# A change to a kernel

A Trainium2 kernel in Tile. Each change is traced through the code before it is run; then its result is given, and at the end why.

## The inputs

From the reference program:

~~~python
kernel_name = 'mk_prb_d1_jaxref_r2_cbaa89'
_drawn_inputs = setup_inputs
def setup_inputs(seed: int=0):
    np.random.seed(seed)
    _w = jnp.asarray
    def _L0_attn_setup():
        import jax, jax.numpy as jnp
        import numpy as np
        import math
        D_MODEL = 512
        NUM_HEADS = 16
        D_HEAD = D_MODEL // NUM_HEADS
        N_FREQ = D_HEAD // 2 + 1
        COMPRESSION_RATIO = 0.5
        def _spectral_filter(t, mask):
            tf = jnp.fft.rfft(t, axis=-1)
            tf = tf * mask
            return jnp.fft.irfft(tf, n=t.shape[-1], axis=-1).astype(t.dtype)
        key = jax.random.key(seed)
        k_x, k_qkv, k_out, k_b, k_m = jax.random.split(key, 5)
        B, S = (2, 1024)
        x = jax.random.normal(k_x, (B, S, D_MODEL), dtype=jnp.float32)
        w_qkv = jax.random.normal(k_qkv, (D_MODEL, 3 * D_MODEL), dtype=jnp.float32) / math.sqrt(D_MODEL)
        w_out = jax.random.normal(k_out, (D_MODEL, D_MODEL), dtype=jnp.float32) / math.sqrt(D_MODEL)
        b_out = jax.random.normal(k_b, (D_MODEL,), dtype=jnp.float32) * 0.01
        init_logit = math.log(COMPRESSION_RATIO / (1.0 - COMPRESSION_RATIO))
        mask_logits = init_logit + 0.1 * jax.random.normal(k_m, (N_FREQ,), dtype=jnp.float32)
        return {'x': x, 'w_qkv': w_qkv, 'w_out': w_out, 'b_out': b_out, 'mask_logits': mask_logits}
    _L0_attn_in = _L0_attn_setup()
    def _L0_ffn_setup():
        import jax, jax.numpy as jnp
        import numpy as np
        EXPERT_NUM = 8
        CAPACITY = 100
        key = jax.random.key(seed)
        k1, k2, k3 = jax.random.split(key, 3)
        B, S, H, E = (8, 1024, 512, EXPERT_NUM)
        x = jax.random.normal(k1, (B, S, H), dtype=jnp.float32)
        w_gate = jax.random.normal(k2, (H, E), dtype=jnp.float32) * 0.02
        w_expert = jax.random.normal(k3, (H, H), dtype=jnp.float32) * 0.02
        b_expert = jnp.zeros((H,), dtype=jnp.float32)
        return {'x': x, 'w_gate': w_gate, 'w_expert': w_expert, 'b_expert': b_expert}
    _L0_ffn_in = _L0_ffn_setup()
    _d = {'L0_attn_x': _L0_attn_in['x'], 'L0_attn_w_qkv': _L0_attn_in['w_qkv'], 'L0_attn_w_out': _L0_attn_in['w_out'], 'L0_attn_b_out': _L0_attn_in['b_out'], 'L0_attn_mask_logits': _L0_attn_in['mask_logits'], 'L0_ffn_w_gate': _L0_ffn_in['w_gate'], 'L0_ffn_w_expert': _L0_ffn_in['w_expert'], 'L0_ffn_b_expert': _L0_ffn_in['b_expert']}
    _x0 = _d['L0_attn_x']
    _d['L0_attn_x'] = jax.random.normal(jax.random.fold_in(jax.random.key(seed), 1), (4, 2048, 512), dtype=_x0.dtype)
    del _x0
    return _d
def setup_inputs(seed=0):
    import zlib
    import numpy as np
    out = dict(_drawn_inputs(seed))
    spreads = {'L0_ffn_b_expert': (0.0, 0.8)}
    factors = {'L0_attn_b_out': 6.026, 'L0_attn_mask_logits': 49.429, 'L0_ffn_w_gate': 6.028}
    for name, (base, spread) in spreads.items():
        noise = np.random.default_rng([zlib.crc32(name.encode()), seed]).standard_normal(out[name].shape)
        drawn = base * np.exp(spread * noise) if base else spread * noise
        out[name] = jnp.asarray(drawn.astype(out[name].dtype))
    for name, factor in factors.items():
        out[name] = (out[name] * factor).astype(out[name].dtype)
    return out
~~~

## The kernel

This version passes the check below. Parts that the changes do not touch are left out, as marked.

~~~python
import itertools
import math
from contextlib import ExitStack
from types import SimpleNamespace
import numpy as np
import concourse.bass as bass
import concourse.tile as tile
from concourse import mybir
from concourse._compat import with_exitstack
F32 = mybir.dt.float32
BF16 = mybir.dt.bfloat16
I32 = mybir.dt.int32
AF = mybir.ActivationFunctionType
ALU = mybir.AluOpType
AX = mybir.AxisListType
PSUM = bass.MemoryType.PSUM
DRAM = bass.MemoryType.DRAM
B, S, DM = 4, 2048, 512
H, DH = 16, 32
NF = DH // 2 + 1
E, CAP = 8, 100
P = 128
NT = S // P
NR = DM // P
HG = P // DH
NG = H // HG
QB = 512
NQ = S // QB
TQ = QB // P
SLOTS = E * CAP
ST = -(-SLOTS // P)
NTAB = 4
# ... lines 33 to 38 stand in the diff
def shape_constants():
    d = np.arange(DH)
    angle = 2.0 * np.pi * np.outer(np.arange(NF), d) / DH
    waves = np.concatenate([np.cos(angle), np.sin(angle)])
    waves[[NF, 2 * NF - 1]] = 0.0
    weight = np.full(NF, 2.0 / DH)
    weight[[0, NF - 1]] = 1.0 / DH
    weighted = waves * np.concatenate([weight, weight])[:, None]
    freq = np.stack([np.tile(weighted, (1, P // DH)), np.tile(waves, (1, P // DH))], axis=1)
    i = np.arange(P)
    eye = np.eye(P)
    upto = i[:, None] <= i[None, :]
    same_head = i[:, None] // DH == i[None, :] // DH
    square = np.stack([eye, upto, same_head], axis=1)
    falling = np.broadcast_to(E - np.arange(E), (P, E))
    token = np.arange(NT)[None, :] * P + i[:, None]
    return {
        "c_freq": freq.astype(np.float32),
        "c_square": square.astype(np.float32),
# ... lines 58 to 60 left out
class InOrder:
    def __init__(self, tc, engine):
        self.tc, self.engine = tc, engine
    def __getattr__(self, name):
        act = getattr(self.engine, name)
        def pinned(*args, **kwargs):
            before = len(self.tc.nc.cur_bb.bb.instructions)
            done = act(*args, **kwargs)
            if "dma_start" in name:
                every = self.tc.nc.cur_bb.bb.instructions
                mine = [i for i in every[before:] if i.engine == done.ins.engine and i is not done.ins]
                last = next(i for i in reversed(every[:before]) if i.engine == done.ins.engine)
                for ins in mine:
                    self.tc.add_manual_dep(
                        ins,
                        last.name,
                        mybir.DependencyInfo(mybir.DependencyClass.NoSync, mybir.DependencyReason.DATA),
                        reason="in order",
                    )
                    last = ins
            return self.tc.keep_in_program_order(done)
        return pinned
@with_exitstack
def attention_and_top1_experts(ctx: ExitStack, tc: tile.TileContext, a: dict, out: bass.AP):
# ... lines 85 to 88 left out
    const = ctx.enter_context(tc.tile_pool(name="const", bufs=1))
    rows = a["L0_attn_x"].rearrange("b s d -> (b s) d")
    out_rows = out.rearrange("b s d -> (b s) d")
    dram1 = ctx.enter_context(tc.tile_pool(name="dram1", bufs=1, space=DRAM))
    scratch = ctx.enter_context(tc.tile_pool(name="scratch", bufs=2, space=DRAM))
    psum = ctx.enter_context(tc.tile_pool(name="psum", bufs=1, space=PSUM))
    array = psum.tile([P, 8, QB], F32, name="array")
    turns = itertools.cycle(range(8))
    def bank():
        return array[:, next(turns), :]
    def joined(i, j):
        if j == i + 1:
            return [(slice(0, 2), array[:, i : i + 2, :])]
        return [(slice(0, 1), array[:, i : i + 1, :]), (slice(1, 2), array[:, j : j + 1, :])]
# ... lines 103 to 110 left out
    ident, upto, same_head = (square[:, j, :] for j in range(3))
# ... lines 112 to 115 left out
    power = const.tile([P, NT], F32, name="power")
# ... lines 117 to 119 left out
    seq = ctx.enter_context(tc.tile_pool(name="seq", bufs=1))
    qkv = ctx.enter_context(tc.tile_pool(name="qkv", bufs=2))
    weights = ctx.enter_context(tc.tile_pool(name="weights", bufs=2))
    chunks = ctx.enter_context(tc.tile_pool(name="chunks", bufs=2))
    probs_pool = ctx.enter_context(tc.tile_pool(name="probs", bufs=3))
    work = ctx.enter_context(tc.tile_pool(name="work", bufs=2))
    small = ctx.enter_context(tc.tile_pool(name="small", bufs=1))
    def chunk(name):
        tag, bufs = ("y", 1) if name == "y" else ("xs", None)
        return chunks.tile([P, TQ, DM], F32, tag=tag, name=name, bufs=bufs)
    def probs(odd):
        name = "odd" if odd else "even"
        return probs_pool.tile([P, 2, 2, QB], F32, tag=name, name=name, bufs=3 if odd else 5)
    wd = [dram1.tile([P, NR, 3, P], F32, name=f"wd{c}") for c in range(NG)]
    wg = {}
    raw = {}
    for s in range(2):
        both = probs(s == 1)
        for g in range(NR // 2):
# ... lines 139 to 141 left out
    masked = work.tile([P, DM], F32, tag="num", name="masked")[0 : 2 * NF, 0:P]
    nc.vector.tensor_scalar(masked, freq[:, 0, :], mask[:, 0:1], None, ALU.mult)
    pf = bank()[:, 0:P]
    nc.tensor.matmul(pf, lhsT=masked, rhs=freq[:, 1, :], start=True, stop=True)
    filt = work.tile([P, DM], F32, tag="den", name="filt", bufs=1)[:, 0:P]
    nc.vector.tensor_tensor(filt, pf, same_head, ALU.mult)
    on = SimpleNamespace(sync=nc.sync)
    on.tensor, on.vector, on.scalar, on.gpsimd = (
        InOrder(tc, engine) for engine in (nc.tensor, nc.vector, nc.scalar, nc.gpsimd)
    )
    def filter_steps(c):
        held = {}
        def turned(s):
            if s == 0:
                held["wt"] = probs(c % 2 == 1)
            pt = bank()
            for r in range(NR):
                on.tensor.transpose(
                    pt[:, r * P : (r + 1) * P], raw[s, r // 2][:, r % 2, c * P : (c + 1) * P], ident
                )
            on.vector.tensor_copy(held["wt"][:, s, 0, :], pt)
        def filtered(s):
            pw = bank()
            wt = held["wt"][:, s]
            for r in range(NR):
                at = slice(r * P, (r + 1) * P)
                on.tensor.matmul(pw[:, at], lhsT=wt[:, 0, at], rhs=filt, start=True, stop=True)
            done = pw.rearrange("p (r n) -> p r n", r=NR)
            if c == 0:
                on.scalar.copy(wg[0][:, :, s, :], done)
            else:
                on.scalar.copy(wt[:, 1, :], pw)
                nc.sync.dma_start(out=wd[c][:, :, s, :], in_=wt[:, 1, :].rearrange("p (r n) -> p r n", r=NR))
        return [lambda f=f, s=s: f(s) for s in range(2) for f in (turned, filtered)]
    xnT = seq.tile([P, NR, S], F32, name="xnT")
    def token_stage(b):
        stats = small.tile([P, NT, 6], F32, name="stats")
        mv = small.tile([P, NT, 2], F32, name="mv")
        rstd = small.tile([P, NT], F32, name="rstd")
        shift = small.tile([P, NT], F32, name="shift")
        held = {}
        def load(n, tile=None):
            held[n] = chunk("xs") if tile is None else tile
            on.sync.dma_start(out=held[n], in_=x[b, n])
        def measure(i):
            on.vector.bn_stats(stats[:, i, :], held[i // TQ][:, i % TQ, :])
            on.vector.bn_aggr(mv[:, i, :], stats[:, i, :])
        def bias(i):
            row = held[i // TQ][:, i % TQ, :]
            on.gpsimd.tensor_tensor(row, row, b_out, ALU.add)
        def first_sums(n):
            on.sync.dma_start(out=o[b, n], in_=held[n])
        def scale(first=0, last=NT, shift_on=None):
            at = slice(first, last)
            on.gpsimd.tensor_scalar(rstd[:, at], mv[:, at, 1], EPS, None, ALU.add)
            on.gpsimd.tensor_tensor(rstd[:, at], rstd[:, at], power[:, at], ALU.pow)
            if shift_on:
                shift_on.scalar_tensor_tensor(
                    out=shift[:, at], in0=mv[:, at, 0], scalar=-1.0, in1=rstd[:, at], op0=ALU.mult, op1=ALU.mult
                )
                return
            on.gpsimd.tensor_tensor(shift[:, at], mv[:, at, 0], rstd[:, at], ALU.mult)
            on.gpsimd.tensor_scalar(shift[:, at], shift[:, at], -1.0, None, ALU.mult)
        def normalize(i):
# ... lines 206 to 217 stand in the diff
            for r in range(NR):
                for n in range(NQ):
                    on.tensor.matmul(
                        pg[DH * n : DH * (n + 1), :],
                        lhsT=w_gate[:, r, :],
                        rhs=xnT[:, r, n * QB : (n + 1) * QB],
                        start=(r == 0),
                        stop=(r == NR - 1),
                    )
            held["byx"] = work.tile([P, QB], F32, tag="byx", name="byx", bufs=1)
            on.scalar.copy(held["byx"], pg)
        def by_token():
            pg = bank()
            for t in range(TQ):
                at = slice(t * P, (t + 1) * P)
                on.tensor.transpose(pg[:, at], held["byx"][:, at], ident)
            on.vector.tensor_copy(
                logits.rearrange("p (n t) e -> p n t e", t=TQ),
                pg.rearrange("p (t n e) -> p n t e", t=TQ, n=NQ)[:, :, :, 0:E],
            )
        full = [P, NT, E]
        probs = small.tile(full, F32, name="probs")
        gate = small.tile([P, NT], F32, name="gate")
        first = small.tile([P, NT], F32, name="first")
        top = small.tile([P, NT], F32, name="top")
        total = small.tile([P, NT], F32, name="total")
        slot = small.tile([P, NT], I32, name="slot")
        entry = small.tile([P, NT, 2], F32, name="entry")
        chosen = small.tile(full, F32, name="chosen")
        placed = small.tile(full, F32, name="placed")
        count = small.tile([P, NT], F32, name="count")
        over = small.tile([P, NT], F32, name="over")
        def wide(row):
            return row.unsqueeze(2).to_broadcast(full)
        def in_array(of):
            copy = bank()[:, 0 : NT * E].rearrange("p (i e) -> p i e", e=E)
            on.scalar.copy(copy, of)
            return copy
# ... lines 256 to 261 stand in the diff
            on.vector.reciprocal(total, total)
            on.gpsimd.tensor_tensor(probs, probs, wide(total), ALU.mult)
        def best():
            on.vector.reduce_max(gate, probs, axis=AX.X)
            on.vector.tensor_tensor(chosen, in_array(probs), wide(gate), ALU.is_equal)
        def ranked():
            on.gpsimd.tensor_tensor(chosen, chosen, falling.unsqueeze(1).to_broadcast(full), ALU.mult)
        def first_best():
            on.vector.reduce_max(first, chosen, axis=AX.X)
            on.vector.tensor_tensor(chosen, in_array(chosen), wide(first), ALU.is_equal)
        def place():
            pp = bank()[:, 0 : NT * E]
            on.tensor.matmul(pp, lhsT=upto, rhs=chosen.rearrange("p i e -> p (i e)"), start=True, stop=False)
            before = carry.unsqueeze(1).to_broadcast(full)
            on.tensor.matmul(pp.rearrange("p (i e) -> p i e", e=E), lhsT=ones, rhs=before, start=False, stop=False)
            for i in range(NT - 1):
                later = NT - 1 - i
                on.tensor.matmul(
                    pp[:, (i + 1) * E :].rearrange("p (i e) -> p i e", e=E),
# ... lines 281 to 285 left out
            on.vector.tensor_tensor(placed, pp.rearrange("p (i e) -> p i e", e=E), chosen, ALU.mult)
        def carry_on():
            here = small.tile([P, E], F32, name="here")
            on.vector.reduce_sum(here, chosen.rearrange("p i e -> p e i"), axis=AX.X)
            on.gpsimd.tensor_tensor(carry, carry, here, ALU.add)
        def locate():
            on.vector.reduce_sum(count, placed, axis=AX.X)
            on.gpsimd.tensor_scalar(over, count, float(CAP), float(FAR), ALU.is_gt, ALU.mult)
            on.gpsimd.tensor_tensor(count, count, over, ALU.add)
        def note():
            on.gpsimd.tensor_scalar(over, first, -float(CAP), float(SLOTS - 1), ALU.mult, ALU.add)
            on.gpsimd.tensor_tensor(count, count, over, ALU.add)
            on.gpsimd.tensor_copy(slot, count)
            on.gpsimd.tensor_scalar(entry[:, :, 0], token, float(b * S), None, ALU.add)
            on.gpsimd.tensor_copy(entry[:, :, 1], gate)
        def enter(i):
            on.gpsimd.indirect_dma_start(
                tables[i % NTAB],
                bass.IndirectOffsetOnAxis(ap=slot[:, i : i + 1], axis=0),
                entry[:, i, :],
                None,
# ... lines 307 to 313 stand in the diff
    wo = {}
    def load_qkv_weights(k):
        wg[k] = weights.tile([P, NR, 3, P], F32, name="wg", bufs=1)
        on.sync.dma_start(out=wg[k], in_=wd[k % NG])
    def load_out_weights(k):
        c = k % NG
        wo[k] = weights.tile([P, DM], F32, name="wo")
        on.sync.dma_start(out=wo[k], in_=a["L0_attn_w_out"][c * P : (c + 1) * P, :])
    def columns(out, lhsT, rhs, **flags):
# ... lines 323 to 361 stand in the diff
        for n in range(NQ)
        for m in range(NQ)
        for t in range(TQ)
        for u in (1, 0)
    ]
    parts, negms = {}, {}
    full_blocks = []
    def max_matmuls(item, half):
        k, n, m, t, u = item
        for h in range(2):
            at = DH * (2 * u + h)
            on.tensor.matmul(
                array[:, half[h], :],
                lhsT=qs[k, n][at : at + DH, t * P : (t + 1) * P],
                rhs=ks[k][at : at + DH, m * QB : (m + 1) * QB],
                start=True,
                stop=True,
            )
    def max_reduce(item, half):
        k, n, m, t, u = item
        if (k, n) not in parts:
            parts[k, n] = small.tile([P, HG, TQ, NQ], F32, name="part", bufs=2)
        for heads, scored in joined(*half):
            part = parts[k, n][:, 2 * u : 2 * u + 2, t, m]
            on.vector.reduce_max(part[:, heads], scored, axis=AX.X)
        if (m, t, u) == (NQ - 1, TQ - 1, 0):
            full_blocks.append((k, n))
    negs = {}
    def max_negate(k, n):
        negs[k, n] = small.tile([P, HG * TQ], F32, name="neg")
        part = parts.pop((k, n)).rearrange("p h t m -> p (h t) m")
        on.vector.tensor_reduce(negs[k, n], part, AX.X, ALU.max, negate=True)
    def max_close(k, n):
        pn = bank()[0 : HG * TQ, 0:P]
        on.tensor.matmul(pn, lhsT=negs.pop((k, n)), rhs=ident, start=True, stop=True)
        rest = small.tile([HG * TQ, P], F32, name="rest")
        row = small.tile([HG * TQ, 3, P], BF16, name="row", bufs=2)
        on.scalar.copy(row[:, 0, :], pn)
        on.scalar.copy(rest, pn)
        closed[k, n] = rest, row
    closed = {}
    def max_split(k, n):
# ... lines 404 to 407 left out
        negms[k, n] = qkv.tile([P, QB], BF16, tag="negm", name="negm", bufs=3)
        for i in range(3):
            on.sync.dma_start(out=negms[k, n][i::DH, :], in_=row[:, i, :])
    taken = {}
    def expert_steps():
        def begin():
            w_exp = chunk("w_exp")
            on.sync.dma_start(out=w_exp, in_=a["L0_ffn_w_expert"].rearrange("(r p) n -> p r n", p=P))
            b_exp = work.tile([P, DM], F32, tag="b_exp", name="b_exp", bufs=1)
            on.sync.dma_start(out=b_exp, in_=a["L0_ffn_b_expert"].partition_broadcast(P))
            entries = small.tile([P, NTAB, ST, 2], F32, name="entries")
            for i, table in enumerate(tables):
                on.sync.dma_start(out=entries[:, i], in_=table.rearrange("(t p) c -> p t c", p=P))
            entry = small.tile([P, ST, 2], F32, name="entry1")
            for i, op in enumerate((ALU.min, ALU.max)):
# ... lines 423 to 425 left out
            who = small.tile([P, ST], I32, name="who")
            on.vector.tensor_copy(who, entry[:, :, 0])
            xg = [chunk("xg"), small.tile([P, ST - TQ, DM], F32, name="xg1")]
            for half in xg:
                on.gpsimd.memset(half, 0.0)
            mv = small.tile([P, ST, 2], F32, name="mv1")
            index = [bass.IndirectOffsetOnAxis(ap=who[:, i : i + 1], axis=0) for i in range(ST)]
            bound = {"bounds_check": B * S - 1, "oob_is_err": False}
            taken.update(mv=mv, w_exp=w_exp, b_exp=b_exp, entry=entry, index=index, bound=bound, xg=xg)
        def row(i):
            return taken["xg"][i // TQ][:, i % TQ, :]
        def fetch(i):
            on.gpsimd.indirect_dma_start(row(i), None, rows, taken["index"][i], **taken["bound"])
        def measure(i):
            stats = small.tile([P, 6], F32, name="stats1")
            on.vector.bn_stats(stats, row(i))
            on.vector.bn_aggr(taken["mv"][:, i, :], stats)
        def scale():
            rstd = small.tile([P, ST], F32, name="rstd1")
            on.gpsimd.tensor_scalar(rstd, taken["mv"][:, :, 1], EPS, None, ALU.add)
            on.gpsimd.tensor_tensor(rstd, rstd, power[:, 0:ST], ALU.pow)
            shift = small.tile([P, ST], F32, name="shift1")
            on.gpsimd.tensor_tensor(shift, taken["mv"][:, :, 0], rstd, ALU.mult)
            on.gpsimd.tensor_scalar(shift, shift, -1.0, None, ALU.mult)
            taken.update(rstd=rstd, shift=shift)
        def expert(i):
            if i >= 2:
                at = slice(i - 2, i - 1)
                pe = bank()
                for r in range(NR):
                    on.tensor.matmul(
# ... lines 457 to 460 left out
                        stop=(r == NR - 1),
                    )
                on.vector.tensor_tensor(row(i - 2), pe, taken["b_exp"], ALU.add)
            if 1 <= i <= ST:
                px = bank()
                for r in range(NR):
                    on.tensor.transpose(px[:, r * P : (r + 1) * P], row(i - 1)[:, r * P : (r + 1) * P], ident)
                taken["xt"] = work.tile([P, QB], F32, tag="byx", name="xt", bufs=1)
                on.scalar.copy(taken["xt"], px)
            if i >= 2:
                on.scalar.activation(row(i - 2), row(i - 2), AF.Copy, scale=taken["entry"][:, at, 1])
            if i < ST:
                at = slice(i, i + 1)
                on.scalar.activation(
                    row(i), row(i), AF.Identity, bias=taken["shift"][:, at], scale=taken["rstd"][:, at]
                )
        return begin, fetch, measure, scale, expert
    def gather_row(i):
        taken["sum"] = work.tile([P, DM], F32, tag="byx", name="yg", bufs=1)
        on.gpsimd.indirect_dma_start(taken["sum"], None, out_rows, taken["index"][i], **taken["bound"])
    def add_row(i):
        row = taken["xg"][i // TQ][:, i % TQ, :]
        on.gpsimd.tensor_tensor(row, row, taken["sum"], ALU.add)
    def scatter_row(i):
        row = taken["xg"][i // TQ][:, i % TQ, :]
        on.gpsimd.indirect_dma_start(out_rows, taken["index"][i], row, None, **taken["bound"])
    def scores(k, n, j, u, half):
        for h in range(2):
            at = DH * (2 * u + h)
            on.tensor.matmul(
                half[h],
                lhsT=ks[k][at : at + DH, j * P : (j + 1) * P],
                rhs=qs[k, n][at : at + DH, :],
# ... lines 494 to 496 left out
    def shift(k, n, u, half):
        for h in range(2):
            at = DH * (2 * u + h)
            on.tensor.matmul(
                half[h],
# ... lines 502 to 504 left out
                stop=False,
            )
    def four_heads(out, weights, pr, **flags):
        for h in range(HG):
            at = slice(DH * h, DH * (h + 1))
            on.tensor.matmul(out[at], lhsT=weights(at), rhs=pr[:, h // 2, h % 2, :], **flags)
    def products(k, n, j, tile, num):
        po = bank()
        four_heads(po, lambda at: vs[k][:, j, at], tile, start=True, stop=True)
        if j == 0:
            on.scalar.copy(num, po)
        else:
            on.vector.tensor_tensor(num, num, po, ALU.add)
    def row_sums(tiles):
        pf = bank()
        for tile in tiles:
            four_heads(pf, lambda at: ones[:, 0:DH], tile, start=tile is tiles[0], stop=tile is tiles[-1])
        return pf
    def project(k, ot, t):
# ... lines 524 to 558 stand in the diff
            on.scalar.copy(held["y"][:, t, :], project(k, held["ot"], t))
# ... lines 560 to 568 stand in the diff
        ot = work.tile([P, QB], F32, tag="factor", name="ot", bufs=1)
        den = work.tile([P, QB], F32, tag="den", name="den", bufs=1)
        for t in range(TQ):
            cols = slice(t * P, (t + 1) * P)
            on.vector.reciprocal(den[:, cols], pf[:, cols])
            on.gpsimd.tensor_tensor(ot[:, cols], num[:, cols], den[:, cols], ALU.mult)
        for t in range(TQ):
            on.vector.tensor_tensor(y[:, t, :], y[:, t, :], project(k, ot, t), ALU.add)
            if t % 2 == 1:
                on.sync.dma_start(out=o[b, n, :, t - 1 : t + 1, :], in_=y[:, t - 1 : t + 1, :])
    load, measure, scale, normalize, turn, first_route, first_bias, first_sums = token_stage(0)
    load(0)
    load(1)
    load(2, chunk("y"))
    load(3, probs(False).rearrange("p u h q -> p (u h) q"))
    wg[0] = weights.tile([P, NR, 3, P], F32, name="wg", bufs=1)
    nc.sync.dma_start(out=wg[0][:, :, 2, :], in_=w_qkv[:, :, 2 * DM : 2 * DM + P])
    for c in range(1, NG):
        cols = slice(2 * DM + c * P, 2 * DM + (c + 1) * P)
        nc.sync.dma_start(out=wd[c][:, :, 2, :], in_=w_qkv[:, :, cols])
    filters = [filter_steps(c) for c in range(NG)]
    turned, filtered = ([f[2 * s + i] for f in filters for s in range(2)] for i in range(2))
    for i in range(2 * NG + 1):
        if i < 2 * NG:
            turned[i]()
        if i > 0:
            filtered[i - 1]()
# ... lines 596 to 608 stand in the diff
        measure(TQ + i)
    first_projections[0]()
    scale(2 * TQ, 3 * TQ, on.vector)
    for i in range(2 * TQ, 3 * TQ):
        if i == 3 * TQ - 1:
            first_projections[1]()
        normalize(i)
        measure(TQ + i)
    scale(3 * TQ, NT, on.vector)
    falling = const.tile([P, E], F32, name="falling")
    nc.scalar.dma_start(out=falling, in_=a["c_falling"])
    token = const.tile([P, NT], F32, name="token")
    nc.scalar.dma_start(out=token, in_=a["c_token"])
    w_gate = const.tile([P, NR, DH], F32, name="w_gate")
    nc.gpsimd.memset(w_gate, 0.0)
    nc.scalar.dma_start(out=w_gate[:, :, 0:E], in_=a["L0_ffn_w_gate"].rearrange("(r p) e -> p r e", p=P))
    b_out = const.tile([P, DM], F32, name="b_out")
    nc.scalar.dma_start(out=b_out, in_=a["L0_attn_b_out"].partition_broadcast(P))
    tables = [dram1.tile([ST * P, 2], F32, name=f"table{i}") for i in range(NTAB)]
    nobody = const.tile([P, ST, 2], F32, name="nobody")
    nc.gpsimd.memset(nobody, 0.0)
    nc.gpsimd.memset(nobody[:, :, 0], float(FAR))
# ... lines 631 to 643 stand in the diff
        if i == 30:
            early = small.tile([P, 1], F32, name="early")
            on.scalar.activation(early, ones[:, 0:1], AF.Exp)
        half = next(turns), next(turns)
        max_matmuls(item, half)
        max_reduce(item, half)
        if i in ahead:
            ahead[i]()
        while full_blocks:
            closing[i + 2] = full_blocks.pop(0)
            max_negate(*closing[i + 2])
# ... lines 655 to 664 stand in the diff
    def in_stage(which, *args):
# ... lines 666 to 733 stand in the diff
        for u in range(2):
            engine.tensor_tensor(tile[:, u], tile[:, u], sum_before[:, u], ALU.add)
    pairs, adds, full, splits = {}, {}, {}, {}
    left = None
# ... lines 738 to 744 stand in the diff
            for w in range(NW):
# ... lines 746 to 757 stand in the diff
                        half = bank(), bank()
                        mate = maxima.pop(0) if maxima else None
                        shift(k, n, u, half)
                        if mate:
                            mh = next(turns), next(turns)
                            max_matmuls(mate, mh)
                        scores(k, n, j, u, half)
                        for h in range(2):
                            on.scalar.activation(tiles[j][:, u, h, :], half[h], AF.Exp, scale=SCALE)
                        if mate:
                            max_reduce(mate, mh)
                    while full_blocks:
                        filled = full_blocks.pop(0)
                        max_negate(*filled)
                        full[window + 1] = filled
                    if left:
                        products(*left)
                    left = k, n, j, tiles[j], num
# ... lines 776 to 782 stand in the diff
                    pairs[window + 1] = tiles[even], tiles[odd]
                    if 0 < w:
                        due, engine = (2, on.gpsimd) if maxima else (3, on.vector)
                        adds[window + due] = tiles[even], tiles[even - WIN], engine
                if last and w == NW - 2:
# ... lines 788 to 802 stand in the diff
    "L0_attn_x",
    "L0_attn_w_qkv",
    "L0_attn_w_out",
    "L0_attn_b_out",
    "L0_attn_mask_logits",
    "L0_ffn_w_gate",
    "L0_ffn_w_expert",
    "L0_ffn_b_expert",
]
def kernel(**inputs):
    import concourse.bacc as bacc
    from concourse.bass_utils import run_bass_kernel_spmd
    nc = bacc.Bacc("TRN2", target_bir_lowering=False, num_devices=1)
    host = {n: np.ascontiguousarray(inputs[n]) for n in _INS}
    host.update(shape_constants())
    arrays, args = {}, {}
    for name, value in host.items():
        arrays[f"in_{name}_dram"] = value
        args[name] = nc.dram_tensor(
            f"in_{name}_dram", value.shape, mybir.dt.from_np(value.dtype), kind="ExternalInput"
        ).ap()
    out = nc.dram_tensor("out_0_dram", (B, S, DM), F32, kind="ExternalOutput").ap()
    with tile.TileContext(nc) as tc:
        attention_and_top1_experts(tc, args, out)
    r = run_bass_kernel_spmd(nc, [arrays], core_ids=[0])
    return r.results[0]["out_0_dram"]
~~~

## The check

Each version is built for the chip and then run in the instruction-level simulator with its race detector on. The run must end, and the outputs must be finite and agree with the reference within bounds. A version can fail by a data race, a semaphore race, a deadlock, NaN or inf, wrong values, a read of memory that it has not written, or a refusal by the build. The simulator fills memory that was never written with NaN and refuses most reads of bytes that still belong to an earlier tile. Tile gives a tile its slot at its first write; tiles of one tag take their slots in the order in which the code first writes them, while other ready work may be reordered; a deadlock over slots is found when the kernel is built. The race detector takes semaphore waits and drains, with what follows from them, as order. Queue order serves between TensorE's matmuls and transposes, except in the row-tile case below; on another engine it does not order a compute instruction's write after an earlier compute instruction's read, whatever the distance. It also counts as data races, when nothing orders them, two engines on one PSUM bank and 32-partition quadrant, reads included; two matmuls from different row tiles of one tiling mode into one bank and quadrant; and two Pool instructions in which different Q7 cores both read or both write the same 16 partitions, the cores being counted from each operand's start partition. A wait on an engine's compute instruction covers its earlier compute instructions. Most reads of SBUF or PSUM bytes last written under another tensor's name are refused, padding included.

## Change 1, to the kernel above

~~~diff
--- before.py
+++ after.py
@@ -33,6 +33,7 @@
 FAR = 1 << 20
 EPS = 1e-5
 SCALE = 1.0 / math.sqrt(DH)
+PART = 64
 WIN = 2
 NW = NT // WIN
 MAX_AHEAD = 40
@@ -206,12 +207,11 @@
             xn = held[i // TQ][:, i % TQ, :]
             on.scalar.activation(xn, xn, AF.Identity, bias=shift[:, i : i + 1], scale=rstd[:, i : i + 1])
         def turn(i):
-            for j in (i, i + 1):
-                px = bank()
-                xn = held[j // TQ][:, j % TQ, :]
-                for r in range(NR):
-                    on.tensor.transpose(px[:, r * P : (r + 1) * P], xn[:, r * P : (r + 1) * P], ident)
-                on.scalar.copy(xnT[:, :, j * P : (j + 1) * P], px.rearrange("p (r n) -> p r n", r=NR))
+            px = bank()
+            xn = held[i // TQ][:, i % TQ, :]
+            for r in range(NR):
+                on.tensor.transpose(px[:, r * P : (r + 1) * P], xn[:, r * P : (r + 1) * P], ident)
+            on.scalar.copy(xnT[:, :, i * P : (i + 1) * P], px.rearrange("p (r n) -> p r n", r=NR))
         logits = small.tile([P, NT, E], F32, name="logits")
         def score():
             pg = bank()
@@ -256,6 +256,7 @@
         def below_top():
             on.vector.reduce_max(top, logits, axis=AX.X)
             on.gpsimd.tensor_tensor(probs, logits, wide(top), ALU.subtract)
+        def exponentials():
             on.scalar.activation(probs, probs, AF.Exp)
         def divide():
             on.vector.reduce_sum(total, probs, axis=AX.X)
@@ -307,7 +308,7 @@
                 bounds_check=SLOTS - 1,
                 oob_is_err=False,
             )
-        route = [score, by_token, below_top, divide, best, ranked, first_best, place, carry_on, locate, note]
+        route = [score, by_token, below_top, exponentials, divide, best, ranked, first_best, place, carry_on, locate, note]
         route += [lambda i=i: enter(i) for i in range(NT)]
         return load, measure, scale, normalize, turn, route, bias, first_sums
     qs, ks, vs = {}, {}, {}
@@ -323,39 +324,42 @@
         for h in range(HG):
             at = slice(DH * h, DH * (h + 1))
             on.tensor.matmul(out[at], lhsT=lhsT[:, at], rhs=rhs, **flags)
-    def query_key(k, n, s):
-        cols = slice(n * QB, (n + 1) * QB)
-        pq = bank()
+    def query_key(k, n, s, first, last):
+        here, cols = slice(first * P, last * P), slice(n * QB + first * P, n * QB + last * P)
+        pq = bank()[:, here]
         for r in range(NR):
             columns(pq, wg[k][:, r, s, :], xnT[:, r, cols], start=(r == 0), stop=(r == NR - 1))
         if s == 0:
-            qs[k, n] = qkv.tile([P, QB], F32, tag="q", name="q", bufs=5)
-            on.scalar.copy(qs[k, n], pq)
+            if first == 0:
+                qs[k, n] = qkv.tile([P, QB], F32, tag="q", name="q", bufs=5)
+            on.scalar.copy(qs[k, n][:, here], pq)
         else:
-            if n == 0:
+            if n == 0 and first == 0:
                 ks[k] = qkv.tile([P, S], F32, tag="k", name="k")
             on.scalar.copy(ks[k][:, cols], pq)
-    def value(k, n):
-        if n == 0:
+    def value(k, n, first, last):
+        if n == 0 and first == 0:
             vs[k] = qkv.tile([P, NT, P], F32, tag="v", name="v")
         pv = bank()
-        for t in range(TQ):
+        for t in range(first, last):
             i = n * TQ + t
-            tok = slice(t * P, (t + 1) * P)
             for r in range(NR):
                 columns(
-                    pv[:, tok],
+                    pv[:, t * P : (t + 1) * P],
                     xnT[:, r, i * P : (i + 1) * P],
                     wg[k][:, r, 2, :],
                     start=(r == 0),
                     stop=(r == NR - 1),
                 )
-        on.scalar.copy(vs[k][:, n * TQ : (n + 1) * TQ, :], pv.rearrange("p (t d) -> p t d", t=TQ))
-    def projections(k):
+        done = pv[:, first * P : last * P].rearrange("p (t d) -> p t d", d=P)
+        on.scalar.copy(vs[k][:, n * TQ + first : n * TQ + last, :], done)
+    def projections(k, tiles=1):
         order = [(query_key, 0, 1), (query_key, 0, 0)]
         order += [(query_key, n, 1) for n in range(1, NQ)] + [(query_key, 1, 0)]
         order += [(value, n) for n in range(NQ)] + [(query_key, n, 0) for n in range(2, NQ)]
-        return [lambda f=f, at=at: f(k, *at) for f, *at in order]
+        return [
+            lambda f=f, at=at, t=t: f(k, *at, t, t + tiles) for f, *at in order for t in range(0, TQ, tiles)
+        ]
     stream = [
         (k, n, m, t, u)
         for k in range(B * NG)
@@ -524,35 +528,19 @@
         pj = bank()
         columns(pj, ot[:, t * P : (t + 1) * P], wo[k], start=True, stop=True)
         return pj
-    def close_steps(k, n, num, acc):
+    def close_steps(k, n):
         b = k // NG
         held = {}
         def fold():
-            den = work.tile([P, QB], F32, tag="den", name="den", bufs=1)
-            on.scalar.copy(den, row_sums([acc]))
-            held["sums"] = scratch.tile([HG, QB], F32, name="sums")
-            on.sync.dma_start(out=held["sums"], in_=den[0::DH, :])
-        def fold_here():
+            held["den"] = work.tile([P, QB], F32, tag="den", name="den", bufs=1)
             held["factor"] = work.tile([P, QB], F32, tag="factor", name="factor", bufs=1)
-            on.vector.reciprocal(held["factor"], row_sums([acc]))
-        def fetch():
-            held["few"] = small.tile([P, HG * QB // P], F32, name="few", bufs=2)
-            on.sync.dma_start(out=held["few"], in_=held["sums"].rearrange("h (c e) -> (h c) e", e=HG * QB // P))
-        def invert():
-            on.vector.reciprocal(held["few"], held["few"])
-            held["inverse"] = scratch.tile([HG, QB], F32, name="inverse")
-            on.sync.dma_start(
-                out=held["inverse"].rearrange("h (c e) -> (h c) e", e=HG * QB // P), in_=held["few"]
-            )
-        def spread():
-            held["factor"] = work.tile([P, QB], F32, tag="factor", name="factor", bufs=1)
-            for h in range(HG):
-                on.sync.dma_start(
-                    out=held["factor"][DH * h : DH * (h + 1)], in_=held["inverse"][h].partition_broadcast(DH)
-                )
+            on.scalar.copy(held["den"], row_sums([ended[k, n][1]]))
+        def invert(i):
+            at = slice(i * PART, (i + 1) * PART)
+            on.vector.reciprocal(held["factor"][:, at], held["den"][:, at])
         def divide():
             held["ot"] = work.tile([P, QB], F32, tag="ot", name="ot", bufs=1)
-            on.gpsimd.tensor_tensor(held["ot"], num, held["factor"], ALU.mult)
+            on.gpsimd.tensor_tensor(held["ot"], ended[k, n][0], held["factor"], ALU.mult)
         def result(t):
             if t == 0:
                 held["y"] = chunk("y")
@@ -560,9 +548,13 @@
         def add():
             on.gpsimd.dma_start(out=o[b, n], in_=held["y"], accum_op=ALU.add)
         if (k, n) == (B * NG - 1, NQ - 2):
-            return [(3, fold_here), (4, divide), (5, result, 0), (5, result, 1), (6, result, 2), (6, result, 3), (7, add)]
-        steps = [(2, fold), (3, fetch), (4, invert), (5, spread), (7, divide)]
-        return steps + [(8, result, 0), (8, result, 1), (9, result, 2), (9, result, 3), (10, add)]
+            steps = [(7, 1, fold)] + [(8 + i // 2, 0, invert, i) for i in range(QB // PART)]
+            first = 12
+        else:
+            steps = [(5, 1, fold)] + [(6 + i, 0, invert, i) for i in range(QB // PART)]
+            first = 15
+        steps += [(first + t, 1, result, t) for t in range(TQ)]
+        return steps + [(first + TQ - 1 + first % 2, 0, add)], (first - first % 2, divide)
     def close_last(k, n, num, tiles, y):
         b = k // NG
         pf = row_sums(tiles)
@@ -596,13 +588,12 @@
         if 2 * NG - TQ <= i < 2 * NG:
             measure(i - 2 * NG + TQ)
     nc.sync.dma_start(out=wd[0], in_=wg[0])
-    first_projections = projections(0)
+    first_projections = projections(0, TQ)
     scale(0, TQ, on.vector)
     for i in range(TQ):
         normalize(i)
         measure(TQ + i)
-        if i % 2 == 1:
-            turn(i - 1)
+        turn(i)
     scale(TQ, 2 * TQ, on.vector)
     for i in range(TQ, 2 * TQ):
         normalize(i)
@@ -631,13 +622,13 @@
     for table in tables:
         nc.sync.dma_start(out=table.rearrange("(t p) c -> p t c", p=P), in_=nobody)
     load_out_weights(0)
-    ahead = {1: lambda: turn(4), 3: lambda: turn(6), 6: first_projections[2]}
-    ahead.update({9: lambda: turn(8), 11: lambda: turn(10), 14: first_projections[3]})
-    ahead.update({17: lambda: turn(12), 19: lambda: turn(14), 22: first_projections[4]})
+    ahead = {6: first_projections[2], 14: first_projections[3], 22: first_projections[4]}
     ahead.update({28: first_projections[5], 33: first_projections[6]})
-    ahead.update({4 + j: lambda j=j: normalize(12 + j) for j in range(0, 2)})
-    ahead.update({7 + j: lambda j=j: normalize(14 + j) for j in range(0, 2)})
-    first_projections = first_projections[7:]
+    for i, item in ((4, 1), (8, 9), (12, 17)):
+        ahead.update({item + 2 * j: lambda i=i + 2 * j: (turn(i), turn(i + 1)) for j in range(2)})
+    ahead.update({4: lambda: normalize(12), 5: lambda: normalize(13)})
+    ahead.update({7: lambda: normalize(14), 8: lambda: normalize(15)})
+    first_projections = projections(0)[7 * TQ :]
     on.sync = InOrder(tc, nc.sync)
     closing = {}
     for i, item in enumerate(stream[:MAX_AHEAD]):
@@ -655,10 +646,33 @@
         if i in closing:
             max_close(*closing[i])
             max_split(*closing[i])
-    GW = NQ * NW
-    agenda = [[] for _ in range(B * NG * GW + 2 * NW)]
-    def at(window, step, *args):
-        agenda[window].append(lambda: step(*args))
+    HB = NT
+    GH = NQ * HB
+    END = B * NG * GH
+    agenda = [[] for _ in range(END + 2 * HB)]
+    heads = [[] for _ in agenda]
+    costs = [0.0] * len(agenda)
+    ended = {}
+    def at(half, step, *args, cost=0):
+        agenda[half].append(lambda: step(*args))
+        costs[half] += cost
+    def spread(steps, last):
+        base = steps[0][1]
+        def places(level):
+            half, done, found = base, costs[base], []
+            for cost, first, _ in steps:
+                while half < first or done + cost / 2 > level * (half - base + 1):
+                    half += 1
+                    if half > last:
+                        return None
+                    done += costs[half]
+                done += cost
+                found.append(half)
+            return found
+        found = next(filter(None, (places(level / 32) for level in range(16, 400))))
+        for (cost, _, step), half in zip(steps, found):
+            at(half, step, cost=cost)
+        return found
     stage = {}
     def begin_stage(b):
         stage["all"] = token_stage(b)
@@ -666,68 +680,96 @@
         stage["all"][which](*args)
     def follow_route(i):
         stage["all"][5][i]()
+    def plan_route(first, step):
+        costs_of = {0: NR, 1: 1, 7: 3}
+        for i in range(ROUTE):
+            at(first + 2 * i, step, i, cost=costs_of.get(i, 0))
     def place_experts(start):
         begin, fetch, measure, scale, expert = expert_steps()
-        first = start + 18
+        first = start + 36
         at(first, begin)
         for i in range(ST):
-            at(first + 1 + i, fetch, i)
-            at(first + 3 + i, measure, i)
-        at(first + 11, scale)
+            at(first + 2 + 2 * i, fetch, i)
+            at(first + 6 + 2 * i, measure, i)
+        at(first + 22, scale)
         for i in range(ST + 2):
-            at(first + 12 + i, expert, i)
+            at(first + 26 + 2 * i, expert, i, cost=(NR if i >= 2 else 0) + (1 if 1 <= i <= ST else 0))
         for i in range(ST):
-            free = start + GW + i * NW + 11
+            free = start + GH + i * HB + 22
             for step in (gather_row, add_row, scatter_row):
                 at(free, step, i)
-                free += 1
+                free += 2
     def plan(k):
         b, c = divmod(k, NG)
-        start = k * GW
+        start = k * GH
         if k == 0:
-            for i, step in enumerate(first_projections):
-                at(i, step)
-            for i, step in enumerate(first_route):
-                at(NW + i, step)
             for n in range(NQ):
-                at(1 + 4 * n, load, n)
+                at(2 + 8 * n, load, n)
                 for i in range(TQ):
-                    at(3 + 4 * n + i // 2, first_bias, n * TQ + i)
-                at(5 + 4 * n, first_sums, n)
-        if k == (B - 1) * NG:
-            place_experts(start)
+                    at(6 + 8 * n + i, first_bias, n * TQ + i)
+                at(12 + 8 * n, first_sums, n)
         if k + 1 == B * NG:
             return
-        at(start + GW // 2, load_out_weights, k + 1)
-        if k + 2 < B * NG:
-            at(start + GW - 2, load_qkv_weights, k + 2)
+        at(start + GH // 2, load_out_weights, k + 1)
+        last = start + GH - 4
+        steps = []
         if k == 0:
-            at(len(first_projections), load_qkv_weights, 1)
-        first, last = len(first_projections) + 2 if k == 0 else 0, GW - 1
+            done = spread([(1, 0, step) for step in first_projections], 15)
+            at(done[-1] + 1, load_qkv_weights, 1)
+            plan_route(20, lambda i: first_route[i]())
+            ready = done[-1] + 3
         if c == NG - 2 and b + 1 < B:
-            at(start + 10, begin_stage, b + 1)
-            for n, (come, go) in enumerate(((11, 19), (15, 23), (20, 28), (24, GW))):
+            at(start + 20, begin_stage, b + 1)
+            for n, (come, go) in enumerate(((22, 38), (30, 46), (40, 56), (48, GH))):
                 at(start + come, in_stage, 0, n)
                 at(start + go, in_stage, 7, n)
             for i in range(NT):
-                at(start + 13 + i + i // 8, in_stage, 1, i)
-                at(start + 14 + i + i // 8, in_stage, 6, i)
-            at(start + GW - 1, in_stage, 2)
-            at(start + GW - 2, in_stage, 0, 0)
-            at(start + GW + 1, in_stage, 0, 1)
-        elif c == NG - 1:
+                at(start + 26 + 2 * i + 2 * (i // 8), in_stage, 1, i)
+                at(start + 28 + 2 * i + 2 * (i // 8), in_stage, 6, i)
+            at(start + GH - 4, in_stage, 2)
+            at(start + GH - 4, in_stage, 0, 0)
+            at(start + GH + 2, in_stage, 0, 1)
+        pieces = projections(k + 1)
+        if c == NG - 1:
+            late = {8: 9, 12: 14}
+            order = [("turn", i) for i in range(8)] + pieces[:4] + [("turn", i) for i in range(8, 12)]
+            order += pieces[4:8] + [("turn", i) for i in range(12, NT)] + pieces[8:]
+            steps, first = [], start + 1
+            for step in order:
+                if isinstance(step, tuple):
+                    i = step[1]
+                    steps.append((1, start + late[i] if i in late else 0, lambda i=i: in_stage(4, i)))
+                else:
+                    steps.append((1, 0, step))
+            steps[0] = (1, first, steps[0][2])
+            done = spread(steps, last)
+            turned = {i: done[order.index(("turn", i))] for i in range(NT)}
+            for i in range(NT):
+                at(turned[i] - 1, in_stage, 3, i)
             for n in (2, 3):
-                at(start + 2 * n - 1, in_stage, 0, n)
-            for i in range(NT):
-                at(start + i // 2 + i // 8, in_stage, 3, i)
-                if i % 2 == 1:
-                    at(start + i // 2 + i // 8 + 1, in_stage, 4, i - 1)
-            for i in range(len(first_route)):
-                at(start + 10 + i, follow_route, i)
-            first, last = 10, GW - 1
-        steps = projections(k + 1)
-        for i, step in enumerate(steps):
-            at(start + first + (last - first) * i // len(steps), step)
+                at(turned[4 * n - 5] + 1, in_stage, 0, n)
+            plan_route(turned[NT - 1] + 2, follow_route)
+        else:
+            done = spread([(1, ready if k == 0 else start, step) for step in pieces], last)
+        assert done[-4] >= start + 3 * HB and done[-8] >= start + 2 * HB
+        if k + 2 < B * NG:
+            at(done[-1] + 1, load_qkv_weights, k + 2)
+    ROUTE = len(first_route)
+    assert ROUTE == 11 + NT + 1
+    for k in range(B * NG):
+        for n in range(NQ):
+            if (k, n) == (B * NG - 1, NQ - 1):
+                continue
+            end = k * GH + (n + 1) * HB
+            steps, (half, divide) = close_steps(k, n)
+            for after, cost, *step in steps:
+                at(end + after, *step, cost=cost)
+            heads[end + half].append(divide)
+    for block in range(1, B * NG * NQ):
+        costs[block * HB - 4] += 0.5
+    place_experts((B - 1) * NG * GH)
+    for k in range(B * NG):
+        plan(k)
     def pair(first, second):
         on.gpsimd.dma_start(out=first, in_=second, accum_op=ALU.add)
     def add_to(tile, sum_before, engine):
@@ -738,7 +780,6 @@
     window = 0
     maxima = stream[MAX_AHEAD:]
     for k in range(B * NG):
-        plan(k)
         for n in range(NQ):
             num = work.tile([P, QB], F32, tag="num", name="num")
             tiles = {}
@@ -746,12 +787,12 @@
                 even, odd = w * WIN, w * WIN + 1
                 if window in splits:
                     max_split(*splits.pop(window))
+                for step in heads[2 * window]:
+                    step()
                 if window in pairs:
                     pair(*pairs.pop(window))
                 if window in adds:
                     add_to(*adds.pop(window))
-                here = agenda[window]
-                cut = (len(here) + 1) // 2
                 for j in (even, odd):
                     tiles[j] = probs(j == odd)
                     for u in range(2):
@@ -776,7 +817,7 @@
                     if j == even and window in full:
                         splits[window + 1] = full.pop(window)
                         max_close(*splits[window + 1])
-                    for step in here[:cut] if j == even else here[cut:]:
+                    for step in agenda[2 * window + (j == odd)]:
                         step()
                 last = (k, n) == (B * NG - 1, NQ - 1)
                 if not last or w < NW - 2:
@@ -788,15 +829,11 @@
                     y = chunk("xs")
                     on.sync.dma_start(out=y, in_=o[B - 1, n])
                 window += 1
-            if not last:
-                for after, *step in close_steps(k, n, num, tiles[NT - WIN]):
-                    at(window + after, *step)
+            ended[k, n] = num, tiles[NT - WIN]
     products(*left)
     add_to(*adds.pop(window))
-    for step in agenda[window]:
-        step()
     close_last(k, n, num, [tiles[j] for j in (NT - 4, NT - 3, NT - 2, NT - 6, NT - 1)], y)
-    for steps in agenda[window + 1 :]:
+    for steps in agenda[2 * window :]:
         for step in steps:
             step()
 _INS = [
~~~

### Trace

1. Hunks in order.
- `PART = 64` is added.
- `turn(i)` handles one token tile: one bank, 128 columns of `xnT`.
- The route's Exp becomes its own step, `exponentials`.
- `query_key`/`value` take `first, last` and touch part of a bank and part of `qs`, `ks`, `vs`.
- `close_steps` loses its DRAM round trip (`sums`, `few`, `inverse`). It now writes `den`, inverts it in 64-column pieces into `factor`, and divides.
- Prologue: single turns, and a rebuilt `ahead`.
- The agenda goes from windows to halves, with `heads`, `costs` and `spread`. Route, experts, stages and projections are replanned, all before the main loop.
- Main loop: `heads[2 * window]` runs ahead of `pair` and `add_to`, `agenda[2 * window + (j == odd)]` at the end of each half, and `ended` carries `num` and the sum tile.

2. Prologue. `ahead` gets pairs of turns at 1, 3 (tiles 4..7), 9, 11 (8..11) and 17, 19 (12..15). The default `i=i + 2 * j` binds each value. Keys 4, 5, 7, 8 normalize 12..15, before 17. Projection 2 (key n=1) at 6 precedes item 8 (m=1), projection 3 at 14 precedes 16, projection 4 at 22 precedes 24, and projection 5 (query n=1) at 28 precedes 32. `projections(0)[7 * TQ :]` drops 28 of 48 entries: keys, queries 0 and 1, and value n=0, which item 33 runs with `tiles=4` and which creates `vs[0]`. The remaining 20 never meet `n == 0`, and queries 2 and 3 start at `first == 0`, so each tile is created before use.

3. Are k=0's 20 steps placed before their readers? `spread` runs from base 0 to 15, and `costs[12]` holds 0.5. The last step needs 19.5 + 0.5 <= 16·L, so L = 40/32 = 1.25. Up to p = 16, step p lands at ceil((p+0.5)/1.25) − 1. Value steps 0..11 land by half 9, while token tile 4 is first read in half 5 and tile 15 in half 16. Query 2 (p=12..15) lands at 9, 10, 11, 12. Maxima in half h take items 40+2h and 41+2h, so block (0,2), item 64, starts at h=12 with t=0, t=1 at 13, t=3 at 15. Each piece precedes its read.

4. Do later pieces arrive in time? Relative to k's start, the maxima of (k+1,0) begin at h=44, m=1 at 48, m=3 at 56, and n=1 at 60. The 48 pieces spread over about 61 halves put key 0 and query 0 in the first dozen, all keys before about 30, and query 1 before about 40. For k=0 the base is 18 and roughly 72 cost units share 43 halves: the first eight pieces are done near 24. Values are due by 64 and `last` is 60. No read comes early.

5. Could the five `q` slots deadlock? Query 0 of k+1 is the fifth tile. Query 1 needs k's query 0 released, whose last scores are in half 15. For ordinary k, piece 20 comes after about 25 cost units at a level near 1.15, hence past half 20; for k=0 it is near 30. Queries 2 and 3 are guarded by `done[-8] >= start + 2 * HB` and `done[-4] >= start + 3 * HB`. At near-uniform spread the pieces are near 50 and 56, so neither assertion fires. `wg` has one slot and reloads at `done[-1] + 1`, after its last reader.

6. Stage changes, c = 3. About 64 steps plus 21 other cost units over 60 halves give a level near 1.43. Turns 0..4 land near start+1, 2, 2, 3, 4. `load(1)` is at start+2 (GH+2 from c=2), and normalize(4) at turned[4]−1, about start+3. For chunk 2: load at turned[3]+1, about 4, and normalize(8) at no less than 9−1 = 8, so the older held tile is not picked up. For chunk 3: load near 9, normalize(12) at no less than 13. Key n=0 follows eight turns, and keys n>=1 follow all sixteen. The previous batch's projections ended by start−4, so overwriting `xnT` is ordered after its readers.

7. First pass in c = 2. Measures run 26..58 and biases 28..60. `first_sums` at 38, 46, 56, 64 follow biases 3, 7, 11, 15 at 34, 42, 52, 60. `scale` at 60 follows measure 15 at 58. The two `xs` slots: reload 0 at 60 follows chunk 2's store at 56, and reload 1 at 66 follows 64. No cycle.

8. Route length. Twelve names (score through note) plus 16 entries are 28, matching `ROUTE == 11 + NT + 1`. For batch 3 it begins near start+27 of k=11 and lasts 54 halves, ending near 81, while `begin` of the experts is at 64+36=100, so the tables are read after every entry. `begin_stage` reuses the small tags long after the route's last step.

9. Close steps. The final addition into the sum tile runs at the start of window 1 or 2, half 2 or 4; `fold` at 5 reads it, before window 3 needs another even tile. Inverts at 6..13 cover 8·64=512 columns of `factor`, and the divide is at head 14. `num`'s slot is next written at half 17. Results run 15..18 and the add is at 19; the next `ot` comes at 30 and the next `y` at 31. The special block: fold 7, inverts 8..11, divide at head 12, results 12..15, and the add at 15 appended after the result, all inside the last block, half 1023. `heads` indices are even, so each is executed.

10. Could a scatter lose an add? Gather, sum and scatter sit at block offsets 6, 8, 10; ordinary adds are at offset 3, and the special one at 15. No accumulate into `out` falls between gather and scatter. `byx` goes from the last expert step (78) to the first gather (86). `w_exp` is dead before `y` asks for an `xs` slot.

11. PSUM. A piece uses 128 columns of a bank, while other users of the bank may touch other columns. The PSUM page of the Trainium skill counts collisions by bank and quadrant whatever the columns, but bank-level tracking within a tensor serializes TensorE with the reader. Each group's `start` clears its own quadrant, and each piece is copied whole. `value` copies only `first * P : last * P`, written just before. The GPSIMD divide reads SBUF only, and the reciprocal reads `den` in SBUF.

12. Forecast. Nothing was followed to a failure. The riskiest new access is the maxima's read of query 2 at half 12 of k=0, closed by level 1.25, which places its pieces at 9, 10, 11, 12. Some risk remains in the computed placements and in unshown lines. The version should pass.

Verdict before the run: it passes the check (chance of passing: 82 in 100).

### Result

The version passed the check. It also gave the right result on a Trainium2 chip.

## Why change 1 passed

A near version deadlocked:

~~~text
DeadlockException: Deadlock detected!
Tile wg_3160 (needed by I-3161, InstDMACopy from kernel.py::69) is waiting for a slot of tag 'wg' (without tag= or offset=, a tile's tag is its name) of pool 'weights' (bufs=1); all of that tag's slots are held by wg_1344.
Tile q_3049 (needed by I-3050, InstTensorCopy from kernel.py::69) is waiting for a slot of tag 'q' (without tag= or offset=, a tile's tag is its name) of pool 'qkv' (bufs=5); all of that tag's slots are held by q_1114, q_1237, q_1551, q_2125, q_2923.
If the tiles on a line above must be live at the same time, raise bufs= for their tag or give some of them another tag.
  line 862, in kernel: with tile.TileContext(nc) as tc:
~~~

From that version to this one:

~~~diff
--- before.py
+++ after.py
@@ -658,18 +658,17 @@
         costs[half] += cost
     def spread(steps, last):
+        base = steps[0][1]
         def places(level):
-            half, filled, found = 0, {}, []
+            half, done, found = base, costs[base], []
             for cost, first, _ in steps:
-                half = max(half, first)
-                while costs[half] + filled.get(half, 0) + cost / 2 > level:
+                while half < first or done + cost / 2 > level * (half - base + 1):
                     half += 1
                     if half > last:
                         return None
-                filled[half] = filled.get(half, 0) + cost
+                    done += costs[half]
+                done += cost
                 found.append(half)
             return found
-        level = next(v / 16 for v in range(8, 400) if places(v / 16))
-        found = places(level)
-        print('PLAN', level, found)
+        found = next(filter(None, (places(level / 32) for level in range(16, 400))))
         for (cost, _, step), half in zip(steps, found):
             at(half, step, cost=cost)
@@ -753,4 +752,5 @@
         else:
             done = spread([(1, ready if k == 0 else start, step) for step in pieces], last)
+        assert done[-4] >= start + 3 * HB and done[-8] >= start + 2 * HB
         if k + 2 < B * NG:
             at(done[-1] + 1, load_qkv_weights, k + 2)
~~~

The tightest place is the `q` tag: `bufs=5` holds four query tiles of one group plus the next group's first. Query 3 of group k+1 therefore needs the slot of group k's query 2, whose last `scores` are issued in half 47. Instructions wrapped by `InOrder` keep program order on their engine, so a copy placed earlier holds up its engine while its tile waits for a slot whose readers the code issues after it.

The near version's `places` capped each half separately. For k=0, 48 pieces had at most 49 halves left (`ready` recounts to 12, `last` is 60), and the halves already costed force level 1.5. That puts two pieces in each free half from the front. Recounted, query 2 starts at half 38, after 31, and query 3 at half 40, before 48.

The message fits: q_3049 waits on five held tiles, likely q(0,2), q(0,3), q(1,0), q(1,1), q(1,2). It does not name groups. wg_3160, the next reload, waits behind it.

The new `done + cost / 2 > level * (half - base + 1)` spreads pieces over the whole range: query 3 starts at about half 58 for k=0 and 57 for an ordinary group. The assert states the slot rule. The rule comes from the code and the message.

The trace in hindsight. Step 5 decided it: it names both slot conditions and the two assertions that guard them. Its figures are off. Step 4's "roughly 72 cost units" recounts to 68.5. Its "near 24" is 26. Step 5's "for k=0 it is near 30" is half 39, since route and close costs push query 1 back. "near 50" for query 2 is 54 for an ordinary group and 55 for k=0. "about 25 cost units at a level near 1.15" is 29.5 at 1.125, so piece 20 of an ordinary group lands at half 26. Step 6: "start+1, 2, 2, 3, 4" is start+2, 3, 4, 4, 6, because halves start+1, start+2 and start+5 already carry cost 1. Its "21 other cost units" recounts to 20, for a level of about 1.41, and normalize(4) and chunk 2's load are both at start+5. Step 8: "near start+27" is about start+25. All conclusions stand. The pass settles step 12's doubt about the computed placements and the unshown lines.

To carry over. When a planner moves the first write of tiles that share a few slots, work out the half in which each needed slot is released and check that the writer is placed after it. A cap per half can pack work to the front, where a cumulative cap spreads it.
